# A change to a kernel

A Trainium2 kernel in raw Bass. Each change is traced through the code before it is run; then its result is given, and at the end why.

## The inputs

From the reference program:

~~~python
kernel_name = 'mk_gnn_resnorm_d2_gnn_r8_b2e21c'
~~~

The reference program's inputs, by name, type and shape:

~~~text
x: float32 [12500, 128]
src: int32 [212500]
dst: int32 [212500]
edge_type_8: int32 [212500]
edge_weight: float32 [212500]
L0_gnn_W_msg: float32 [128, 128]
L0_gnn_b_msg: float32 [128]
L0_gnn_W_out: float32 [128, 128]
L0_gnn_b_out: float32 [128]
L1_gnn_w1: float32 [8, 128, 128]
L1_gnn_sl1: float32 [128, 128]
L1_gnn_b1: float32 [128]
L1_gnn_w2: float32 [8, 128, 128]
L1_gnn_sl2: float32 [128, 128]
L1_gnn_b2: float32 [128]
~~~

## The kernel

This version passes the check below. Parts that the changes do not touch are left out, as marked.

~~~python
from contextlib import ExitStack
import concourse.bass as bass
from concourse import mybir
P = 128
F32 = mybir.dt.float32
I32 = mybir.dt.int32
ALU = mybir.AluOpType
ACT = mybir.ActivationFunctionType
AX = mybir.AxisListType.X
UNROLL = 4
RING = 2 * UNROLL
TPG = 8
HALF = TPG // 2
GROUP = TPG * P
ROWS = 104
NO_NODE = float(1 << 20)
ROW = 1079
HALVES = 2
LAG_TRIM = 2
MOST = 80
LN_EPS = 1e-5
class Block:
    def __init__(self, b, first, u, ring=UNROLL, late=0):
        self.b = b
        self.n = b + first
        self.u = u % ring
        self.late = late
class At:
    def __init__(self, s, u):
        self.s = s
        self.u = u
        self.static = isinstance(s, int)
    def block(self, behind, count, first=0):
        if self.static and not 0 <= self.s + self.u - behind < count:
            return None
        return Block(self.s + (self.u - behind), first, self.u - behind)
    def group(self, q, per_step, count, first=0):
        g = self.s * per_step + (self.u * per_step + q)
        if self.static and not 0 <= g < count:
            return None
        return Block(g, first, self.u * per_step + q, RING, 1)
def pipeline(eng, emit, steps, full):
    lo = -(-(full[0] + UNROLL) // UNROLL)
    hi = max(full[1] // UNROLL, lo)
    for s in range(lo * UNROLL):
        emit(At(s - s % UNROLL, s % UNROLL))
    if hi > lo:
        with eng.Fori(lo, hi) as i:
            for u in range(UNROLL):
                emit(At(i * UNROLL, u))
    for s in range(hi * UNROLL, steps):
        emit(At(s - s % UNROLL, s % UNROLL))
def need(eng, sem, value):
    if isinstance(value, int) and value <= 0:
        return
    eng.wait_ge(sem, value)
def build(nc, x, src, dst, edge_type, edge_weight, W_msg, b_msg, W_out, b_out,
          w1, sl1, b1, w2, sl2, b2, out):
    N, D = x.shape
    E = src.shape[0]
    R = w1.shape[0]
    assert D == P
    BLOCKS = -(-N // P)
    NP = BLOCKS * P
    TAIL = N - (BLOCKS - 1) * P
    GROUPS = -(-(-(-E // GROUP)) // RING) * RING
    EXTRA = -(-BLOCKS // RING) * RING
    SLOTS = -(-(GROUPS + EXTRA) // ROWS) * ROWS
    CHUNKS = SLOTS // ROWS
    assert GROUPS == 2 * ROWS and UNROLL % 2 == 0
    LAG = -(-(GROUPS // 2 * P - N) // P)
    HALF0 = (1, 0, 0)
    PAIR = RING // UNROLL
    TRIMMED = -(-E // ROW)
    SIDE = -(-TRIMMED // HALVES)
    FULL = E // ROW
    COUNT = (GROUPS, TRIMMED, TRIMMED)
    FIRST = (0, GROUPS, GROUPS + TRIMMED)
    LAGS = (LAG, LAG_TRIM, LAG_TRIM)
    RD = R * D
    H = RD // 2
    ctx = ExitStack()
    with ctx:
        def sb(name, shape, dt=F32):
            return ctx.enter_context(nc.sbuf_tensor(name, shape, dt))
        def sem(name):
            return ctx.enter_context(nc.semaphore(name))
        def ring_sems(name, n):
            return [sem(f"{name}{i}") for i in range(n)]
        msg_table = nc.dram_tensor("msg_table", (N, D), F32, kind="Internal").ap()
        rel_tables = [nc.dram_tensor(f"rel_table{i}", (NP * R, D), F32, kind="Internal").ap()
                      for i in range(2)]
        x1_dram = nc.dram_tensor("x1_dram", (NP, D), F32, kind="Internal").ap()
        kind_line = nc.dram_tensor("kind_line", (NP + P,), F32, kind="Internal").ap()
        agg = sb("agg", [P, NP + P])
        msg_index = sb("msg_index", [P, SLOTS, TPG], I32)
        rel_index = sb("rel_index", [P, SLOTS, TPG], I32)
# ... lines 98 to 100 left out
        unfit_sb = sb("unfit_sb", [1, 1], I32)
        ident = sb("ident", [P, P])
        columns = sb("columns", [P, P])
        ones = sb("ones", [P, P])
# ... lines 105 to 134 left out
        picked = sb("picked", [P, RD])
        kind_of = sb("kind_of", [P, BLOCKS])
        chosen = sb("chosen", [P, 2, R])
        low2 = sb("low2", [SIDE, HALVES])
# ... lines 139 to 151 left out
        before = sb("before", [P, P])
        quads = rows[0:ROWS, 0:RING // 2, :, :].rearrange("p u t (n f) -> p (u t n) f", f=4)
        sorted_dram = nc.dram_tensor("sorted_edges", (SLOTS * GROUP, 4), F32,
                                     kind="Internal").ap()
        member, fill, rank = (picked[:, k * P:k * P + BLOCKS] for k in range(3))
        fill_int = picked[:, 3 * P:3 * P + BLOCKS].bitcast(I32)
        slot = sb("slot", [P, 1], I32)
        slot_f = sb("slot_f", [P, 1])
        quad = sb("quad", [P, 4])
        bank = [ctx.enter_context(nc.psum_tensor(f"bank{i}", [P, 512], F32)) for i in range(8)]
        ps_tab = [bank[0], bank[1]]
        ps_edge = [bank[2], bank[3]]
        ps_a = bank[4]
        ps_t = [bank[6], bank[7]]
        ps_turn = bank[6]
        ps_self = bank[7]
        ps_sheet = [bank[4], bank[5]]
        ps_columns = bank[5][:, 0:P]
        ps_bm = bank[5][:, P:P + D]
        s_const = sem("s_const")
        s_w = sem("s_w")
        s_raw = [ring_sems(f"s_raw{c}", 4) for c in range(2)]
        class LayoutSems:
            def __init__(self, name):
                if name == "lay":
                    self.clear = sem(f"{name}_clear")
                self.dve = sem(f"{name}_dve")
                self.flt = sem(f"{name}_flt")
                self.tr = sem(f"{name}_tr")
                self.te = sem(f"{name}_te")
                self.low = sem(f"{name}_low")
                self.cnt = sem(f"{name}_cnt")
                self.flag = sem(f"{name}_flag")
        lay, lay2 = LayoutSems("lay"), LayoutSems("lay2")
        s_quads = sem("s_quads")
        s_part = sem("s_part")
        s_partuse = sem("s_partuse")
# ... lines 189 to 196 left out
        class NodeSems:
            def __init__(self, name, ln=False, table=False):
# ... lines 199 to 206 left out
                    self.bn = sem(f"{name}_bn")
                    self.mv = sem(f"{name}_mv")
                    self.std = sem(f"{name}_std")
                    self.rstd = sem(f"{name}_rstd")
                    self.norm = sem(f"{name}_norm")
                    self.nst = ring_sems(f"{name}_nst", UNROLL)
                if ln and table:
                    self.t = sem(f"{name}_t")
                if table:
                    self.feat = sem(f"{name}_feat")
                    self.prod = sem(f"{name}_prod")
                    self.tabd = sem(f"{name}_tabd")
                if table and name != "msg":
                    self.own = sem(f"{name}_own")
                    self.taba = sem(f"{name}_taba")
                    self.agg = sem(f"{name}_agg")
                    self.pick = sem(f"{name}_pick")
                    self.joined = sem(f"{name}_joined")
                if table:
                    self.tst = ring_sems(f"{name}_tst", UNROLL)
        msg_sems = NodeSems("msg", table=True)
        node_sems = [NodeSems("n0", ln=True, table=True), NodeSems("n1", table=True),
                     NodeSems("n2", ln=True)]
        s_cut = sem("s_cut")
        s_pool_turn = sem("s_pool_turn")
        s_dve_turn = sem("s_dve_turn")
        s_zero = sem("s_zero")
        s_spread = sem("s_spread")
        class EdgeSems:
            def __init__(self, name):
                self.index = sem(f"{name}_index")
                self.rows = [ring_sems(f"{name}_rows{k}", 2) for k in range(RING)]
                self.hot = sem(f"{name}_hot")
                self.scaled = sem(f"{name}_scaled")
                self.ready = sem(f"{name}_ready")
                self.prod = sem(f"{name}_prod")
                self.added = sem(f"{name}_added")
# ... lines 244 to 260 left out
        IN_ORDER = 2
        LOADS = [1, 3]
        BATCHES = 8
        def load_edges(eng, c):
            if c:
                eng.wait_ge(lay.clear, 1)
            for k, a in enumerate((src, dst, edge_type, edge_weight)):
                left = min(E - c * ROWS * GROUP, ROWS * GROUP)
                full, part = divmod(left, GROUP)
                at, done = c * ROWS * GROUP, 0
# ... lines 271 to 279 left out
        def load_sorted(eng):
            for c in range(CHUNKS):
                need(eng, lay2.tr, BATCHES * c)
                eng.dma_start(quads, sorted_dram[c * ROWS * GROUP:(c + 1) * ROWS * GROUP, :]
                              .rearrange("(p n) f -> p n f", p=ROWS)).then_inc(s_quads, 16)
        def dve_layout(sems, chunks, sorted_edges):
            link = [0]
            def linked(ins):
                ins.then_inc(sems.dve, 1)
                link[0] += 1
                nc.vector.wait_ge(sems.dve, link[0])
            f_src, f_rel, f_place = (a[0:ROWS, :] for a in flt)
            for c in range(chunks):
# ... lines 293 to 302 left out
                linked(nc.vector.tensor_reduce(out=low[:, c:c + 1], in_=e_dst, axis=AX,
                                               op=ALU.min))
                linked(nc.vector.tensor_scalar(low[:, c:c + 1], low[:, c:c + 1], float(N), None,
                                               ALU.min))
                need(nc.vector, sems.tr, BATCHES * c - 4)
                linked(nc.vector.tensor_scalar(f_place, e_dst, low[:, c:c + 1], None,
                                               ALU.subtract))
                need(nc.vector, sems.tr, BATCHES * c - 2)
                if not sorted_edges:
                    linked(nc.vector.tensor_scalar(f_rel, f_place, float(P), None, ALU.is_ge))
                    linked(nc.vector.tensor_reduce(out=beyond[:, c:c + 1], in_=f_rel, axis=AX,
                                                   op=ALU.add))
                    linked(nc.vector.tensor_tensor(out=early[:, c:c + 1], in0=low[:, c:c + 1],
                                                   in1=least[:, c:c + 1], op=ALU.is_lt))
                    nc.vector.wait_ge(s_raw[c][2], 16 * LOADS[c])
                nc.vector.scalar_tensor_tensor(out=f_rel, in0=e_src, scalar=float(R), in1=e_type,
                                               op0=ALU.mult, op1=ALU.add).then_inc(sems.flt, 1)
            nc.vector.wait_ge(sems.low, 1)
            ins = nc.vector.tensor_copy(base_row[0:1, 0:chunks * ROWS],
                                        bank[0][0:1, 0:chunks * ROWS])
            if not sorted_edges:
                nc.vector.wait_ge(sems.cnt, 1)
                ins = nc.vector.tensor_scalar(fault[0:1, 0:1], bank[1][0:1, 0:1],
                                              float(E - GROUPS * GROUP), None, ALU.add)
            ins.then_inc(sems.flag, 1)
        def pe_layout(sems, chunks, sorted_edges):
# ... lines 329 to 374 left out
        EP = max(d for d in range(1, P + 1) if E % d == 0)
        TILES = E // EP
        PARTS = -(-TILES // GROUP)
        while TILES % PARTS:
            PARTS += 1
        PT = TILES // PARTS
# ... lines 381 to 396 left out
        def dve_sort():
            v = nc.vector
            links = [0]
            def linked(ins):
                ins.then_inc(s_link, 1)
                links[0] += 1
                v.wait_ge(s_link, links[0])
# ... lines 404 to 408 left out
            for n in range(2 * PARTS):
# ... lines 410 to 431 left out
                with v.Fori(0, PT) as t:
                    step = [0]
                    def then(ins):
                        ins.then_inc(s_link, 1)
                        step[0] += 1
                        v.wait_ge(s_link, t * each + (first + step[0]))
                    col = bass.ds(t, 1)
                    then(v.tensor_scalar(member[0:EP, :], columns[0:EP, 0:BLOCKS],
# ... lines 440 to 461 left out
        def pe_sort():
            p = nc.tensor
            for n in range(2 * PARTS):
# ... lines 465 to 472 left out
                with p.Fori(0, PT) as t:
# ... lines 474 to 476 left out
                    p.matmul(bank[1][:, 0:BLOCKS], ones[0:EP, :], member[0:EP, :],
                             start=True, stop=True).then_inc(s_ranked, 1)
        def pool_sort():
            g = nc.gpsimd
# ... lines 481 to 491 left out
        def pass_waits(eng, sem):
            eng.sem_inc(sem, 1)
        def rows_in(st):
            return TAIL if isinstance(st.b, int) and st.b == BLOCKS - 1 else P
        def span(st, n=P):
            if isinstance(st.b, int):
                return slice(st.b * P, st.b * P + n)
            return bass.ds(st.b * P, n)
        def loaded(st):
            return (st.n - st.u + UNROLL) * (16 // UNROLL)
        IDX_LEAD = 3
        EARLY = RING
        def group_cols(a, st, lead):
            return a[:, at_index(st.b + lead), :]
        def at_index(b, size=1):
            return slice(b, b + size) if isinstance(b, int) else bass.ds(b, size)
        def tiles_in(layer, st):
            if layer or st.late:
                return TPG
            return min(TPG, -(-(E - st.b * GROUP) // P))
        def gathered(st, h):
            full = (st.n - st.u + RING * (1 + st.late)) * (16 * HALF // RING)
            if st.late or h == 0:
                return full
            last = Block(GROUPS - 1, 0, GROUPS - 1, RING)
            if last.n <= st.n and last.u == st.u:
                full -= 16 * (TPG - tiles_in(0, last))
            return full
        def act_index(layer, sems, step, lead, first):
            table_index = msg_index if layer == 0 else rel_index
            for q in range(PAIR):
# ... lines 523 to 532 left out
        def act_ready(layer, sems, st):
            tiles = tiles_in(layer, st)
            nc.scalar.wait_ge(sems.hot, st.n + 1)
            for h in range(2):
                if layer == 0:
                    nc.scalar.wait_ge(sems.scaled, st.n * 2 + (h + 1))
                    v = rows[:, st.u, h * HALF:min((h + 1) * HALF, tiles), :]
                    nc.scalar.activation(v, v, ACT.Relu).then_inc(sems.ready, 1)
                else:
                    nc.scalar.wait_ge(sems.rows[st.u][h], gathered(st, h))
                    nc.scalar.sem_inc(sems.ready, 1)
# ... lines 544 to 569 left out
        def early_gathers():
            nc.gpsimd.wait_ge(lay.te, 2)
            for g in range(EARLY):
                if g == RING // 2:
                    nc.gpsimd.wait_ge(lay.te, BATCHES * IN_ORDER)
                    nc.gpsimd.wait_ge(lay.flag, 1)
                static_gather(0, g)
# ... lines 577 to 594 left out
        def act_convert(g):
            for h in range(2):
                i = 2 * g + h
                nc.scalar.wait_ge(s_turned, i + 1)
                need(nc.scalar, s_product, i - 1)
                nc.scalar.activation(sheet_feat[:, h, :], ps_t[h][:, :], ACT.Copy
                                     ).then_inc(s_feat, 1)
        def dve_group(layer, sems, st, lead, spots=place):
# ... lines 603 to 627 left out
        def dve_add(sems, st, lead, bases=base_row):
            k = st.u % 2
            base = nc.vector.value_load(bases[0:1, at_index(st.b + lead)], min_val=0,
                                        max_val=N)
            nc.vector.wait_ge(sems.prod, st.n + 1)
            need(nc.vector, sems.added, st.n)
            window = agg[:, bass.ds(base, P)]
            nc.vector.tensor_tensor(out=window, in0=window, in1=ps_edge[k][:, 0:P],
                                    op=ALU.add).then_inc(sems.added, 1)
        def pe_group(layer, sems, st):
            k = st.u % 2
            tiles = tiles_in(layer, st)
            for h in range(2):
                nc.tensor.wait_ge(sems.ready, st.n * 2 + (h + 1))
                for j in range(min(HALF, tiles - h * HALF)):
                    t = h * HALF + j
                    tile = rows[:, st.u, t, :]
                    ins = nc.tensor.matmul(ps_edge[k][:, 0:P], tile,
                                           onehot[:, k, t, :], start=t == 0, stop=t == tiles - 1)
            ins.then_inc(sems.prod, 1)
        def edge_step(eng, layer, sems, at, groups, lead, first):
            steps = groups // PAIR
            if eng is nc.scalar:
# ... lines 651 to 656 left out
            for q in range(PAIR):
# ... lines 658 to 664 left out
                elif st is not None:
                    if eng is nc.scalar:
                        act_ready(layer, sems, st)
                    elif eng is nc.gpsimd:
                        pool_gather(layer, sems, st, at.block(0, steps, first // PAIR))
                    elif eng is nc.tensor:
                        pe_group(layer, sems, st)
        def edge_loop(eng, layer, sems, groups, lead, first):
            steps = groups // PAIR
            pipeline(eng, lambda at: edge_step(eng, layer, sems, at, groups, lead, first),
                     steps + (eng is nc.vector), (1, steps - IDX_LEAD))
        QUAD = 4
        SHEET = QUAD * P
        SHEETS = -(-N // SHEET)
        CUT = (N - (SHEETS - 1) * SHEET) // QUAD
# ... lines 680 to 683 left out
        ZERO = -(-(NP + P) // SHEETS)
        def parts(st):
            return CUT if isinstance(st.b, int) and st.b == SHEETS - 1 else P
        def move_sheet(eng, st, slot, dram, load, semaphores):
            r = parts(st)
            runs = [(0, r)] if r % 16 == 0 else [(0, r // 16 * 16), (r // 16 * 16, r)]
            for n, (p0, p1) in enumerate(runs):
                if p0 == p1:
                    continue
                far = dram[at_index(st.b * SHEET + p0 * QUAD, (p1 - p0) * QUAD), :].rearrange(
                    "(p u) d -> p (u d)", u=QUAD)
                side = slot[p0:p1, st.u, :]
                to, of = (side, far) if load else (far, side)
                eng.dma_start(to, of).then_inc(semaphores[st.u] if n == 0 else s_cut, 16)
        def load_sheet(eng, st):
            need(eng, msg_sems.xuse, st.n - UNROLL + 1)
            move_sheet(eng, st, sheet_in, x, True, msg_sems.xin)
        def message_table(eng):
            s = msg_sems
            def emit(at):
                st = at.block(0, SHEETS)
                if eng is nc.sync and st is not None:
# ... lines 706 to 708 left out
                    eng.wait_ge(s.tabd, st.n + 1)
                    move_sheet(eng, st, sheet_out, msg_table, False, s.tst)
                if eng is nc.tensor and st is not None:
                    r = parts(st)
# ... lines 713 to 716 left out
                    for u in range(QUAD):
                        ins = eng.transpose(ps_t[st.u % 2][:, u * P:u * P + r],
                                            sheet_in[0:r, st.u, u * D:(u + 1) * D],
                                            ident[0:r, 0:r])
                    ins.then_inc(s.xuse, 1)
                if eng is nc.scalar and st is not None:
                    eng.wait_ge(s.xuse, st.n + 1)
                    need(eng, s.prod, st.n - 1)
                    w = slice(0, parts(st))
                    to, of = (a.rearrange("p (u n) -> p u n", u=QUAD)[:, :, w]
                              for a in (sheet_feat[:, st.u % 2, :], ps_t[st.u % 2][:, :]))
                    eng.activation(to, of, ACT.Copy).then_inc(s.feat, 1)
                    piece = agg[:, st.b * ZERO:min((st.b + 1) * ZERO, NP + P)]
                    eng.activation(piece, ones[:, 0:1].to_broadcast([P, piece.shape[1]]), ACT.Copy,
                                   scale=0.0).then_inc(s_zero, 1)
# ... lines 732 to 739 left out
                if eng is nc.tensor and st is not None:
# ... lines 741 to 743 left out
                    for u in range(QUAD):
                        ins = eng.matmul(ps_sheet[st.u % 2][0:r, u * D:(u + 1) * D],
                                         sheet_feat[:, st.u % 2, u * P:u * P + r], wm[:, :],
                                         start=True, stop=True)
                    ins.then_inc(s.prod, 1)
                    if st.b == FIT_FROM + FIT_BEATS * HALVES + 1:
# ... lines 750 to 752 left out
        PRODUCTS = (3, 0)
        LAST_STAGE = (4, 1, 2)
        LAST_TRIM = (6, 3, 2)
        LOAD_AHEAD = 2
        def batch_end(st):
            return st.u == UNROLL - 1 or (isinstance(st.b, int) and st.b == BLOCKS - 1)
        def short_batch(st):
            return batch_end(st) and st.u < UNROLL - 1
        def batch(st):
            size = (st.u + 1) * P
            if isinstance(st.b, int):
                return slice((st.b - st.u) * P, (st.b - st.u) * P + size)
            return bass.ds((st.b - st.u) * P, size)
        OTHER_BANKS = (BLOCKS - 2, BLOCKS - 1)
        def table_banks(layer, st, trim):
            return ps_edge if trim and st.b == OTHER_BANKS[layer] else ps_tab
        def table_free(eng, layer, sems, st, trim):
            before = st.n
            if trim and st.b == OTHER_BANKS[layer]:
                before = 0
            elif trim and st.b == OTHER_BANKS[layer] + 1:
                before = st.n - 1
            need(eng, sems.taba, before)
            need(eng, sems.tabd, before)
            if trim:
                need(eng, sems.pick, PICKS * before - 1)
            if st.u == 0:
                need(eng, sems.own, st.n)
            if batch_end(st) and not (trim and short_batch(st)):
                need(eng, sems.agg, st.n - st.u)
        def act_start(layer, sems, st):
            nc.scalar.activation(agg[:, batch(st)], ps_self[:, 0:(st.u + 1) * P],
                                 ACT.Identity, bias=br[layer][:, :]
                                 ).then_inc(sems.agg, st.u + 1)
        def act_first(layer, sems, st, trim):
            if st is not None:
                k = st.u % 2
                if trim:
                    groups = PAIR * (st.b + LAGS[layer]) + HALF0[layer]
                    nc.scalar.wait_ge(edge_main.added, min(groups, COUNT[layer]) + FIRST[layer])
                if layer == 1:
                    table_free(nc.scalar, layer, sems, st, trim)
                    nc.scalar.activation(feat[:, st.u, :], agg[:, span(st)], ACT.Relu
                                         ).then_inc(sems.feat, 1)
                else:
                    need(nc.scalar, sems.xuse, st.n)
                    nc.scalar.activation(sums[:, k, :], agg[:, span(st)],
                                         ACT.Copy if layer == 0 else ACT.Relu
                                         ).then_inc(sems.sums, 1)
        def act_nodes(layer, stage, trim):
            sems = node_sems[layer]
            if trim:
                act_first(layer, sems, stage(0), trim)
            st = stage(PRODUCTS[layer] + 3) if trim and layer < 2 else None
            if st is not None and batch_end(st):
                nc.scalar.wait_ge(sems.joined, st.n + 1)
                act_start(layer, sems, st)
            st = stage(PRODUCTS[layer] + 1) if layer < 2 else None
            if st is not None:
                nc.scalar.wait_ge(sems.prod, st.n + 1)
                need(nc.scalar, sems.tst[st.u], loaded(st) - 16)
                nc.scalar.activation(tab[:, st.u, H:RD], table_banks(layer, st, trim)[1][:, :],
                                     ACT.Copy
                                     ).then_inc(sems.taba, 1)
                if batch_end(st) and not trim:
                    nc.scalar.wait_ge(sems.own, st.n + 1)
                    act_start(layer, sems, st)
            st = stage(3) if layer == 0 else None
            if st is not None:
                nc.scalar.wait_ge(sems.t, st.n + 1)
                table_free(nc.scalar, layer, sems, st, trim)
                nc.scalar.activation(feat[:, st.u, :], ps_turn[:, 0:P], ACT.Copy
                                     ).then_inc(sems.feat, 1)
            if not trim:
                act_first(layer, sems, stage(0), trim)
            st = stage(1)
            if st is not None and layer != 1:
                k = st.u % 2
                nc.scalar.wait_ge(sems.mv, st.n + 1)
                need(nc.scalar, sems.rstd, st.n - 1)
                nc.scalar.activation(std[:, k, :], mv[:, k, 1:2], ACT.Sqrt, bias=eps[:, :]
                                     ).then_inc(sems.std, 1)
        def pe_own(layer, sems, st, trim):
            own = feat[:, 0:st.u + 1, :].rearrange("p u n -> p (u n)")
            nc.tensor.matmul(ps_self[:, 0:(st.u + 1) * P], ws[layer][:, :], own, start=True,
                             stop=not trim).then_inc(sems.own, st.u + 1)
        def pe_nodes(layer, stage, trim):
            sems = node_sems[layer]
            st = stage(0) if layer != 1 else None
            if st is not None:
                k = st.u % 2
                nc.tensor.wait_ge(sems.sums, st.n + 1)
                if layer == 0:
                    ins = nc.tensor.matmul(ps_a[:, 0:D], sums[:, k, :], wo[:, :], start=True,
                                           stop=True)
                else:
                    ins = nc.tensor.transpose(ps_a[:, 0:D], sums[:, k, :], ident[:, :])
                ins.then_inc(sems.a, 1)
            st = stage(2) if layer == 0 else None
            if st is not None:
                nc.tensor.wait_ge(sems.norm, st.n + 1)
                nc.tensor.transpose(ps_turn[:, 0:P], normed[:, st.u, :], ident[:, :]
                                    ).then_inc(sems.t, 1)
            st = stage(PRODUCTS[layer]) if layer < 2 else None
            if st is not None:
                nc.tensor.wait_ge(sems.feat, st.n + 1)
                for h in range(2):
                    ins = nc.tensor.matmul(table_banks(layer, st, trim)[h][:, :],
                                           feat[:, st.u, :],
                                           wr[layer][:, h * H:(h + 1) * H], start=True, stop=True)
                ins.then_inc(sems.prod, 1)
                if batch_end(st) and not (trim and short_batch(st)):
                    pe_own(layer, sems, st, trim)
            st = stage(PRODUCTS[layer] + 2) if trim and layer < 2 else None
            if st is not None and batch_end(st):
                if short_batch(st):
                    nc.tensor.wait_ge(sems.agg, st.n - st.u)
                    pe_own(layer, sems, st, trim)
                nc.tensor.wait_ge(sems.pick, PICKS * (st.n + 1))
                for u in range(st.u + 1):
                    b = st.b - st.u + u
                    r = TAIL if b == BLOCKS - 1 else P
                    ins = nc.tensor.matmul(ps_self[:, u * P:(u + 1) * P],
                                           own_row_of(b, r), ident[0:r, :],
                                           start=False, stop=u == st.u)
                ins.then_inc(sems.joined, st.u + 1)
        PICKS = 4
        OWN_ROWS = 6
        def own_row_of(b, r=P):
            k = b % OWN_ROWS
            return own_row[0:r, k * D:(k + 1) * D]
        def dve_pick(layer, sems, st):
            v, k, done = nc.vector, st.u % 2, PICKS * st.n
            if layer == 0:
                v.wait_ge(s_kind, 16 * (st.n + 1))
            v.tensor_scalar(chosen[:, k, :], columns[:, 0:R], kind_of[:, st.b:st.b + 1], None,
                            ALU.is_equal).then_inc(sems.pick, 1)
            v.wait_ge(sems.pick, done + 1)
            for h in range(2):
                if h:
                    v.wait_ge(sems.taba, st.n + 1)
                part = slice(h * R // 2, (h + 1) * R // 2)
                v.tensor_tensor(
                    out=picked[:, h * H:(h + 1) * H].rearrange("p (r e) -> p r e", r=R // 2),
                    in0=table_banks(layer, st, True)[h][:, :].rearrange(
                        "p (r e) -> p r e", r=R // 2),
                    in1=chosen[:, k, part].unsqueeze(2).to_broadcast([P, R // 2, D]),
                    op=ALU.mult).then_inc(sems.pick, 1)
        def dve_own_row(sems, st):
            need(nc.vector, sems.joined, st.n - OWN_ROWS + 1)
            nc.vector.wait_ge(sems.pick, PICKS * st.n + 3)
            nc.vector.tensor_reduce(out=own_row_of(st.b),
                                    in_=picked[:, :].rearrange("p (r e) -> p e r", r=R), axis=AX,
                                    op=ALU.add).then_inc(sems.pick, 1)
        def dve_table(layer, sems, stage, trim):
            st = stage(PRODUCTS[layer] + 1) if layer < 2 else None
            if st is not None:
                nc.vector.wait_ge(sems.prod, st.n + 1)
                need(nc.vector, sems.tst[st.u], loaded(st) - 16)
                nc.vector.tensor_copy(tab[:, st.u, 0:H], table_banks(layer, st, trim)[0][:, :]
                                      ).then_inc(sems.tabd, 1)
                if trim:
                    dve_pick(layer, sems, st)
        def dve_nodes(layer, stage, trim):
            sems = node_sems[layer]
            if not trim:
                dve_table(layer, sems, stage, trim)
            st = stage(2) if layer != 1 else None
            if st is not None:
                k = st.u % 2
                nc.vector.wait_ge(sems.std, st.n + 1)
                nc.vector.reciprocal(rstd[:, k, :], std[:, k, :]).then_inc(sems.rstd, 1)
                nc.vector.wait_ge(sems.rstd, st.n + 1)
# ... lines 926 to 931 left out
            if trim:
                dve_table(layer, sems, stage, trim)
            st = stage(1) if layer != 1 else None
            if st is not None:
                k = st.u % 2
                nc.vector.wait_ge(sems.a, st.n + 1)
                value = ps_a[:, 0:D]
                if layer == 0:
                    value = ps_a[:, D:2 * D]
                    nc.vector.tensor_tensor(out=value, in0=ps_a[:, 0:D], in1=bo[:, :], op=ALU.add
                                            ).then_inc(sems.z, 1)
                    nc.vector.wait_ge(sems.z, st.n + 1)
                nc.vector.wait_ge(sems.xin[st.u], loaded(st))
                need(nc.vector, sems.norm, st.n - 1)
                nc.vector.scalar_tensor_tensor(
                    out=y[:, k, :], in0=value, scalar=0.0, in1=xin[:, st.u, :],
                    op0=ALU.max, op1=ALU.add).then_inc(sems.xuse, 1)
                nc.vector.wait_ge(sems.xuse, st.n + 1)
                nc.vector.bn_stats(stats[:, k, :], y[:, k, :]).then_inc(sems.bn, 1)
                nc.vector.wait_ge(sems.bn, st.n + 1)
                pass_waits(nc.vector, s_dve_turn)
                nc.vector.bn_aggr(mv[:, k, :], stats[:, k, :]).then_inc(sems.mv, 1)
            st = stage(PRODUCTS[layer] + 1) if trim and layer < 2 else None
            if st is not None:
                dve_own_row(sems, st)
        def sync_nodes(layer, stage, trim):
            sems = node_sems[layer]
            st = stage(-LOAD_AHEAD * (PAIR if trim else 1)) if layer != 1 else None
            if st is not None:
                r = rows_in(st) if layer == 0 else P
                need(nc.sync, sems.xuse, st.n - UNROLL + 1)
                nc.sync.dma_start(xin[0:r, st.u, :], (x if layer == 0 else x1_dram)[span(st, r), :]
                                  ).then_inc(sems.xin[st.u], 16)
            st = stage(PRODUCTS[layer] + 1) if layer < 2 else None
            if st is not None:
                nc.sync.wait_ge(sems.tabd, st.n + 1)
                nc.sync.wait_ge(sems.taba, st.n + 1)
                table = rel_tables[layer].rearrange("(n r) d -> n (r d)", r=R)
                nc.sync.dma_start(table[span(st), :], tab[:, st.u, :]).then_inc(sems.tst[st.u], 16)
            st = stage(2) if layer != 1 else None
            if st is not None:
                nc.sync.wait_ge(sems.norm, st.n + 1)
                r = P if layer == 0 else rows_in(st)
                to = x1_dram if layer == 0 else out
                nc.sync.dma_start(to[span(st, r), :], normed[0:r, st.u, :]
                                  ).then_inc(sems.nst[st.u], 16)
        def node_step(eng, layer, stage, trim=False):
            run = {nc.scalar: act_nodes, nc.tensor: pe_nodes, nc.vector: dve_nodes,
                   nc.sync: sync_nodes}.get(eng)
            if run is not None:
                run(layer, stage, trim)
        def half_stage(layer, half):
            def stage(j):
                b, odd = divmod(half - HALF0[layer] - j, PAIR)
                b -= LAGS[layer]
                return Block(b, 0, b) if not odd and 0 <= b < BLOCKS else None
            return stage
        def node_loop(eng, layer):
            last = LOAD_AHEAD + LAST_STAGE[layer]
            pipeline(eng, lambda at: node_step(
                eng, layer, lambda j: at.block(LOAD_AHEAD + j, BLOCKS)), BLOCKS + last,
                (last, BLOCKS - 1))
        def half_rows(c):
            return min(SIDE, TRIMMED - c * SIDE)
        def slot_of(k, c, kind=F32):
            a = slots[k][0:half_rows(c), :]
            return a if kind == F32 else a.bitcast(kind)
        def load_half(eng, c, k, a, beyond=0):
            at, full = c * SIDE * ROW, min(FULL - c * SIDE, SIDE)
            done = 0
            for m in (full // 16 * 16, full % 16):
# ... lines 1003 to 1013 left out
        FIT_FROM = 4
        FIT_BEATS = 7
        def blank_tail(k, value):
            return nc.vector.memset(slots[k].bitcast(I32)[96:half_rows(1), :], value)
        def sync_fit(eng):
            eng.wait_ge(lay.tr, BATCHES * IN_ORDER)
            load_half(eng, 0, 0, dst, 1)
            load_half(eng, 0, 1, src)
            eng.wait_ge(s_pads, 1)
            load_half(eng, 1, 2, dst, 1)
            load_half(eng, 1, 3, src)
        fit_links = [0]
        def dve_fit(n):
            v = nc.vector
            def linked(ins):
                ins.then_inc(s_fit, 1)
                fit_links[0] += 1
                v.wait_ge(s_fit, fit_links[0])
# ... lines 1032 to 1056 left out
            if k == FIT_BEATS - 1:
                linked(v.tensor_reduce(out=faults[0:r, c, 0:1], in_=misfit[:, 0:ROW], axis=AX,
                                       op=ALU.add))
                return
            held_all = bank[3][0:r, :]
            def piece(at):
                w = min(512, ROW - at)
                return slice(at, at + w), held_all[:, 0:w]
            def held_dst(at):
                part, held = piece(at)
                linked(v.tensor_copy(held, d[:, part]))
            def step_of(at):
                part, held = piece(at)
                linked(v.tensor_tensor(out=steps[:, part],
                                       in0=d[:, part.start + 1:part.stop + 1], in1=held,
                                       op=ALU.subtract))
            def differs(at):
                part, held = piece(at)
                linked(v.tensor_tensor(out=held, in0=e[:, part], in1=held, op=ALU.not_equal))
            def excess(at):
                part, held = piece(at)
                linked(v.scalar_tensor_tensor(out=held, in0=held, scalar=-1.0,
                                              in1=steps[:, part], op0=ALU.add, op1=ALU.add))
            def misfits(at):
                part, held = piece(at)
                linked(v.tensor_tensor(out=misfit[:, part], in0=held, in1=steps[:, part],
                                       op=ALU.mult))
# ... lines 1084 to 1104 left out
        FIT_LINKS = HALVES * (3 * 5 + 3)
        ps_fit = bank[2]
        def pe_fit():
            nc.tensor.wait_ge(s_fit, FIT_LINKS)
            for c in range(HALVES):
                r = half_rows(c)
                nc.tensor.matmul(ps_fit[0:1, 0:4], ones[0:r, 0:1], faults[0:r, c, :],
                                 start=c == 0, stop=c == HALVES - 1)
            for c in range(HALVES):
                r = half_rows(c)
                at = 8 + c * SIDE
                ins = nc.tensor.matmul(ps_fit[0:1, at:at + r], low2[0:r, c:c + 1],
                                       ident[0:r, 0:r], start=True, stop=True)
            ins.then_inc(s_fitted, 1)
        def dve_verdict(linked):
            v = nc.vector
            v.wait_ge(s_fitted, 1)
            v.tensor_copy(base2[0:1, 0:TRIMMED], ps_fit[0:1, 8:8 + TRIMMED])
            linked(v.tensor_reduce(out=fault[0:1, 1:2], in_=ps_fit[0:1, 0:4], axis=AX,
                                   op=ALU.add))
            linked(v.tensor_tensor(out=fault[0:1, 1:2], in0=fault[0:1, 1:2],
                                   in1=low2[0:1, 0:1], op=ALU.add))
            linked(v.tensor_tensor(out=fault[0:1, 1:2], in0=fault[0:1, 1:2],
                                   in1=fault[0:1, 0:1], op=ALU.add))
            v.tensor_scalar(unfit_sb[0:1, 0:1], fault[0:1, 1:2], float(GROUPS * GROUP // 2),
                            None, ALU.min).then_inc(s_verdict, 1)
        KINDS, MIXED, PACKED = STAGES_DONE = (1, 2, 3)
        STAGES = len(STAGES_DONE)
        KIND_BITS = 4
        DEPTH = (ROW - 1).bit_length()
        SHORT = MOST.bit_length()
        BUILD_KIND, BUILD_PACK = 0, DEPTH + 1
        BEATS = DEPTH + SHORT + 2
        PIECE = 2 * P
# ... lines 1139 to 1141 left out
        def trim_beats(step):
            if 3 <= step < 9:
                return [(0, 2 * (step - 3)), (0, 2 * (step - 3) + 1)]
            if 10 <= step < 26 and step % 2 == 0:
                return [(0, DEPTH + 1 + (step - 10) // 2)]
            if 30 <= step < 30 + 2 * BEATS and step % 2 == 0:
                return [(1, (step - 30) // 2)]
            return []
        TURNS = {26: (0, 0), 28: (0, 1), 72: (1, 0), 74: (1, 1)}
        RELOAD = 14
        LINES_FROM = 8
        def dve_trim(step):
            v = nc.vector
            def linked(ins):
                ins.then_inc(s_trim, 1)
                trim_links[0] += 1
                v.wait_ge(s_trim, trim_links[0])
# ... lines 1159 to 1230 left out
        def dve_unpack(step):
            v = nc.vector
            def linked(ins):
                ins.then_inc(s_trim, 1)
                trim_links[0] += 1
                v.wait_ge(s_trim, trim_links[0])
# ... lines 1237 to 1242 left out
            def tiled(a):
                return a.rearrange("p (j g) -> p j g", j=HALF)
# ... lines 1245 to 1249 left out
            linked(v.scalar_tensor_tensor(out=spot, in0=tiled(high), scalar=-float(P),
                                          in1=tiled(word), op0=ALU.mult, op1=ALU.add))
            linked(v.tensor_scalar(rel_index[:, groups, tiles].rearrange("p g j -> p j g"),
                                   tiled(high), -1.0, 0.0, ALU.add, ALU.max))
            linked(v.tensor_scalar(word, high, 0.0, NO_NODE, ALU.is_equal, ALU.mult))
            linked(v.tensor_tensor(out=spot, in0=spot, in1=tiled(word), op=ALU.add))
            v.sem_inc(s_unpacked, 1)
        def pe_trim(step):
            c, h = TURNS[step]
            r = half_rows(c)
            n = list(TURNS).index(step)
            nc.tensor.wait_ge(s_stage, STAGES * c + PACKED)
            nc.tensor.wait_ge(edge_main.added, step * PAIR)
            for j in range(HALF):
                t = h * HALF + j
                ins = nc.tensor.transpose(ps_edge[1][:, j * r:(j + 1) * r],
                                          slot_of(3, c)[:, t * P:(t + 1) * P], ident[0:r, 0:r])
            ins.then_inc(s_laid, 1)
            nc.tensor.wait_ge(s_unpacked, n + 1)
        def sync_trim(eng, step):
# ... lines 1270 to 1288 left out
            b = step - LAG - 1
            if 0 <= b < BLOCKS:
                r = TAIL if b == BLOCKS - 1 else P
                eng.wait_ge(s_line, 16 * min(2 * b + 5, TRIMMED))
                need(eng, s_kind, 16 * b)
                eng.dma_start(kind_of[0:r, b:b + 1],
                              kind_line[b * P:b * P + r].rearrange("(p n) -> p n", n=1)
                              ).then_inc(s_kind, 16)
        def fused_edges(eng, layer, step, q):
            first, groups = FIRST[layer], COUNT[layer]
            spots, bases = (place2, base2) if layer else (place, base_row)
            g = step * PAIR + q
            st = Block(g, first, first + g, RING) if g < groups else None
            if eng is nc.gpsimd:
                if st is not None and (layer or g >= EARLY):
                    static_gather(layer, g)
            elif eng is nc.vector:
                if st is not None:
                    dve_group(layer, edge_main, st, 0, spots)
                if 0 < g <= groups:
                    dve_add(edge_main, Block(g - 1, first, first + g - 1, RING), 0, bases)
                if layer == 0 and q and step in TURNS:
                    dve_unpack(step)
# ... lines 1312 to 1327 left out
        def fused_loop(eng, layer):
            halves = PAIR * (BLOCKS - 1 + LAGS[layer]) + HALF0[layer] + LAST_TRIM[layer] + 1
            steps = -(-(COUNT[layer] if eng is nc.gpsimd else halves) // PAIR)
            for s in range(steps):
                for q in range(PAIR):
                    fused_edges(eng, layer, s, q)
                    node_step(eng, layer, half_stage(layer, s * PAIR + q), True)
                if layer == 0 and eng is nc.vector:
                    dve_trim(s)
                if layer == 0 and eng is nc.sync:
                    sync_trim(eng, s)
        def all_stored(eng, ring, blocks=BLOCKS):
            for u in range(UNROLL):
                eng.wait_ge(ring[u], 16 * len(range(u, blocks, UNROLL)))
        def tables_ready(eng, layer):
            if layer == 0:
                all_stored(eng, msg_sems.tst, SHEETS)
                need(eng, s_cut, 32 if CUT % 16 else 0)
            else:
                all_stored(eng, node_sems[layer - 1].tst)
        def layers(eng, unfit):
            def before_edges(layer, trim=False):
                if eng is nc.gpsimd:
                    tables_ready(eng, layer)
                    if layer == 1 and trim:
                        eng.wait_ge(s_unpacked, len(TURNS))
                if eng is nc.vector and layer:
                    eng.wait_ge(node_sems[layer - 1].agg, BLOCKS)
            def before_nodes(layer):
                if eng is nc.sync and layer == 2:
                    all_stored(eng, node_sems[0].nst)
            with eng.If(unfit == 0):
                for layer in range(3):
                    before_edges(layer, True)
                    before_nodes(layer)
                    fused_loop(eng, layer)
            with eng.If(unfit != 0):
                for layer in range(3):
                    before_edges(layer)
                    if eng is not nc.sync:
                        first = layer * (GROUPS + EXTRA)
                        edge_loop(eng, layer, edge_main, GROUPS, 0, first)
                        eng.wait_ge(edge_main.added, first + GROUPS)
                        edge_loop(eng, layer, edge_main, EXTRA, GROUPS, first + GROUPS)
                        eng.wait_ge(edge_main.added, first + GROUPS + EXTRA)
                    before_nodes(layer)
                    if eng is not nc.gpsimd:
                        node_loop(eng, layer)
        def window_check(eng):
            eng.wait_ge(s_verdict, 1)
            return eng.value_load(unfit_sb[0:1, 0:1], min_val=0, max_val=GROUPS * GROUP)
# ... lines 1379 to 1386 left out
        WEIGHTS = 16 * (len(weights) + len(rel_weights))
        @block.sync
        def _(eng):
            load_edges(eng, 0)
            load_edges(eng, 1)
            for b in range(UNROLL):
                load_sheet(eng, Block(b, 0, b))
            for to, a in rel_weights:
                eng.dma_start(to, a).then_inc(s_w, 16)
            sync_fit(eng)
            message_table(eng)
# ... lines 1398 to 1400 left out
            layers(eng, unfit)
            for ring in (node_sems[0].tst, node_sems[0].nst, node_sems[1].tst, node_sems[2].nst):
                all_stored(eng, ring)
        @block.gpsimd
        def _(eng):
            eng.iota(columns[:, :], [[1, P]], base=0, channel_multiplier=0,
                     allow_small_or_imprecise_dtypes=True)
            eng.iota(least[:, :], [[ROWS * P // 2, IN_ORDER]], base=P // 2 - LAG * P,
                     channel_multiplier=P // 2, allow_small_or_imprecise_dtypes=True)
            eng.iota(least2[:, :], [[SIDE * P // 2, HALVES]], base=P - LAG_TRIM * P,
                     channel_multiplier=P // 2, allow_small_or_imprecise_dtypes=True)
            eng.memset(kind_of[:, :], 0.0)
            eng.memset(fewest[:, :], float(ROW - GROUP)).then_inc(s_const, 1)
            eng.memset(ones[:, :], 1.0)
            eng.memset(eps[:, :], LN_EPS)
            eng.memset(ident[:, :], 0.0).then_inc(s_const, 1)
            eng.wait_ge(s_const, 2)
            eng.affine_select(out=fewest[:, :], in_=fewest[:, :], compare_op=ALU.is_ge, fill=0.0,
                              base=FULL - 1, pattern=[[-SIDE, HALVES]], channel_multiplier=-1)
            eng.affine_select(out=ident[:, :], in_=ident[:, :], compare_op=ALU.not_equal,
                              fill=1.0, base=0, pattern=[[-1, P]], channel_multiplier=1)
            eng.affine_select(out=before[:, :], in_=ones[:, :], compare_op=ALU.is_ge,
# ... lines 1423 to 1435 left out
        def _(eng):
            eng.wait_ge(s_const, 3)
            dve_layout(lay, IN_ORDER, False)
            message_table(eng)
            unfit = window_check(eng)
            with eng.If(unfit != 0):
                dve_sort()
                dve_layout(lay2, CHUNKS, True)
                eng.wait_ge(lay2.te, BATCHES * CHUNKS)
                eng.wait_ge(lay2.flag, 1)
# ... lines 1446 to 1454 left out
        def _(eng):
            eng.wait_ge(s_const, 3)
            pe_layout(lay, IN_ORDER, False)
            eng.wait_ge(s_w, WEIGHTS)
            message_table(eng)
            unfit = window_check(eng)
            with eng.If(unfit != 0):
                pe_sort()
                pe_layout(lay2, CHUNKS, True)
            layers(eng, unfit)
        @block.scalar
        def _(eng):
            for to, a in weights:
                eng.dma_start(to, a).then_inc(s_w, 16)
            act_layout(lay, IN_ORDER)
            message_table(eng)
            unfit = window_check(eng)
            with eng.If(unfit != 0):
                act_layout(lay2, CHUNKS)
            eng.wait_ge(s_w, WEIGHTS)
            layers(eng, unfit)
_INS = ['x', 'src', 'dst', 'edge_type_8', 'edge_weight', 'L0_gnn_W_msg', 'L0_gnn_b_msg',
        'L0_gnn_W_out', 'L0_gnn_b_out', 'L1_gnn_w1', 'L1_gnn_sl1', 'L1_gnn_b1', 'L1_gnn_w2',
        'L1_gnn_sl2', 'L1_gnn_b2']
def kernel(**inputs):
# ... lines 1480 to 1485 left out
    for name in _INS:
        a = _np.ascontiguousarray(inputs[name])
        arrays[f"in_{name}_dram"] = a
        args.append(nc.dram_tensor(f"in_{name}_dram", a.shape, _mybir.dt.from_np(a.dtype),
                                   kind="ExternalInput").ap())
    args.append(nc.dram_tensor("out_0_dram", inputs["x"].shape, _mybir.dt.float32,
# ... lines 1492 to 1496 left out
~~~

## The check

Each version is built for the chip and then run in the instruction-level simulator with its race detector on. The run must end, and the outputs must be finite and agree with the reference within bounds. A version can fail by a data race, a semaphore race, a deadlock, NaN or inf, wrong values, a read of memory that it has not written, or a refusal by the build. The simulator fills memory that was never written with NaN and refuses most reads of bytes that still belong to an earlier tile.

## Change 1, to the kernel above

~~~diff
--- before.py
+++ after.py
@@ -167,6 +167,9 @@
         ps_self = bank[7]
         ps_sheet = [bank[4], bank[5]]
         ps_columns = bank[5][:, 0:P]
+        THREE = 3
+        ps_join3 = bank[6][:, P:(1 + THREE) * P]
+        ps_join1 = bank[4][:, 2 * P:3 * P]
         ps_bm = bank[5][:, P:P + D]
         s_const = sem("s_const")
         s_w = sem("s_w")
@@ -222,6 +225,7 @@
                     self.agg = sem(f"{name}_agg")
                     self.pick = sem(f"{name}_pick")
                     self.joined = sem(f"{name}_joined")
+                    self.mixed = sem(f"{name}_mixed")
                 if table:
                     self.tst = ring_sems(f"{name}_tst", UNROLL)
         msg_sems = NodeSems("msg", table=True)
@@ -805,7 +809,7 @@
                 act_first(layer, sems, stage(0), trim)
             st = stage(PRODUCTS[layer] + 3) if trim and layer < 2 else None
             if st is not None and batch_end(st):
-                nc.scalar.wait_ge(sems.joined, st.n + 1)
+                nc.scalar.wait_ge(sems.own, st.n + 1)
                 act_start(layer, sems, st)
             st = stage(PRODUCTS[layer] + 1) if layer < 2 else None
             if st is not None:
@@ -835,7 +839,7 @@
         def pe_own(layer, sems, st, trim):
             own = feat[:, 0:st.u + 1, :].rearrange("p u n -> p (u n)")
             nc.tensor.matmul(ps_self[:, 0:(st.u + 1) * P], ws[layer][:, :], own, start=True,
-                             stop=not trim).then_inc(sems.own, st.u + 1)
+                             stop=True).then_inc(sems.own, st.u + 1)
         def pe_nodes(layer, stage, trim):
             sems = node_sems[layer]
             st = stage(0) if layer != 1 else None
@@ -869,12 +873,12 @@
                     nc.tensor.wait_ge(sems.agg, st.n - st.u)
                     pe_own(layer, sems, st, trim)
                 nc.tensor.wait_ge(sems.pick, PICKS * (st.n + 1))
+                need(nc.tensor, sems.mixed, st.n - st.u)
                 for u in range(st.u + 1):
                     b = st.b - st.u + u
                     r = TAIL if b == BLOCKS - 1 else P
-                    ins = nc.tensor.matmul(ps_self[:, u * P:(u + 1) * P],
-                                           own_row_of(b, r), ident[0:r, :],
-                                           start=False, stop=u == st.u)
+                    to = ps_join3[:, u * P:u * P + r] if u < THREE else ps_join1[:, 0:r]
+                    ins = nc.tensor.transpose(to, own_row_of(b, r), ident[0:r, 0:r])
                 ins.then_inc(sems.joined, st.u + 1)
         PICKS = 4
         OWN_ROWS = 6
@@ -904,6 +908,20 @@
             nc.vector.tensor_reduce(out=own_row_of(st.b),
                                     in_=picked[:, :].rearrange("p (r e) -> p e r", r=R), axis=AX,
                                     op=ALU.add).then_inc(sems.pick, 1)
+        def dve_join(sems, st):
+            nc.vector.wait_ge(sems.agg, st.n + 1)
+            nc.vector.wait_ge(sems.joined, st.n + 1)
+            first = (st.b - st.u) * P
+            three = min((st.u + 1) * P, THREE * P)
+            if st.b == BLOCKS - 1:
+                three = min(three, st.u * P + TAIL)
+            v = agg[:, first:first + three]
+            ins = nc.vector.tensor_tensor(out=v, in0=v, in1=ps_join3[:, 0:three], op=ALU.add)
+            if st.u >= THREE:
+                ins.then_inc(sems.mixed, THREE)
+                v = agg[:, first + THREE * P:first + (THREE + 1) * P]
+                ins = nc.vector.tensor_tensor(out=v, in0=v, in1=ps_join1, op=ALU.add)
+            ins.then_inc(sems.mixed, 1 if st.u >= THREE else st.u + 1)
         def dve_table(layer, sems, stage, trim):
             st = stage(PRODUCTS[layer] + 1) if layer < 2 else None
             if st is not None:
@@ -954,6 +972,9 @@
             st = stage(PRODUCTS[layer] + 1) if trim and layer < 2 else None
             if st is not None:
                 dve_own_row(sems, st)
+            st = stage(PRODUCTS[layer] + 3) if trim and layer < 2 else None
+            if st is not None and batch_end(st):
+                dve_join(sems, st)
         def sync_nodes(layer, stage, trim):
             sems = node_sems[layer]
             st = stage(-LOAD_AHEAD * (PAIR if trim else 1)) if layer != 1 else None
@@ -1353,6 +1374,8 @@
                         eng.wait_ge(s_unpacked, len(TURNS))
                 if eng is nc.vector and layer:
                     eng.wait_ge(node_sems[layer - 1].agg, BLOCKS)
+                    if trim:
+                        eng.wait_ge(node_sems[layer - 1].mixed, BLOCKS)
             def before_nodes(layer):
                 if eng is nc.sync and layer == 2:
                     all_stored(eng, node_sems[0].nst)
~~~

### Trace

1. The hunks in order.
 - Names: `ps_join3` is bank 6, columns 128:512. `ps_join1` is bank 4, columns 256:384. `THREE` is 3.
 - `NodeSems` gains `mixed` for n0 and n1.
 - `act_nodes`: the trimmed `act_start` waits on `own` instead of `joined`.
 - `pe_own`: `stop=True`, so the group in `ps_self` (bank 7) closes at once.
 - `pe_nodes`: the join waits on `mixed`. It becomes fp32 transposes of `own_row` into banks 6 and 4, no longer accumulating matmuls into bank 7.
 - New `dve_join` adds those banks into `agg` and increments `mixed`.
 - `dve_nodes`: `dve_join` runs at stage `PRODUCTS+3`, last in the half.
 - `before_edges`: the Vector engine also waits for `mixed >= BLOCKS` in the trimmed branch.

2. Half schedule, layer 0. `half_stage` gives block b stage j at half 1+2(b+LAG)+j. Call j the offset of block b. At even offsets of b the even stages of neighbours run: at offset 4, stage 2 of b+1 and stage 0 of b+2; at offset 6, stage 2 of b+2 and stage 0 of b+3. At offset 5, stage 3 of b+1 and stage 1 of b+2 run. With b=3 (u=3, a batch end), the join is at offset 5, and `act_start` and `dve_join` are at offset 6.

3. `act_start` on `own`. For b=3 the wait is `own >= 4`, and `pe_own` adds 4 at stage 3. Bank 7 then holds only the own product. Can the next `pe_own` overwrite it early? ScalarE's `table_free` has `need(eng, sems.agg, st.n - st.u)` at a batch end, and TensorE waits on the resulting `feat`. The short batch waits on `agg` directly. Bank 7 is therefore ordered.

4. Values and shapes of the join. `own_row_of(b, r)` is [r,128] in SBUF, and the transpose gives [128,r] fp32 in PSUM; identity [r,r] fits. For a full batch u=0,1,2 land at bank 6 columns 128, 256 and 384, and u=3 in `ps_join1`. `dve_join` adds columns 0:384 of `ps_join3` to `agg[:, first:first+384]`, then the fourth block. In the short last batch of two, `three` becomes 128+TAIL, exactly what was written. Each add has one PSUM operand and one SBUF operand, which VectorE allows. The old sum own + bias + picked row is reproduced.

5. Semaphore `mixed`. Batch 0 adds 3 then 1; the join of b=7 needs `st.n - st.u` = 4. All increments come from VectorE, and 4 is reached only with both adds complete. A short batch adds `st.u + 1`, so the total is BLOCKS. `joined` still rises by `st.u + 1`.

6. Deadlock? `dve_join(3)` at offset 6 waits on `agg >= 4` (ScalarE, same half) and `joined >= 4` (TensorE, offset 5). TensorE's join needs `pick >= 16`, made by `dve_own_row(3)` at offset 4. ScalarE in offset 6 first needs `xuse` from stage 1 of block 5 and the adds through that half, both earlier in VectorE's program. The last half is covered: `LAST_TRIM` is 6 for layer 0 and 3 for layer 1, equal to `PRODUCTS+3`. No cycle appears.

7. Who reads `agg` afterwards? `dve_add` of the next layer follows the new `mixed >= BLOCKS`, and `act_first` there waits on `added`, which follows those adds. `own_row` reuse waits on `joined`, raised after the transposes have read it. In layer 1 neither `ps_a` nor `ps_turn` is used; layer 2's `ps_a` comes after `added`, hence after `mixed`. The address ordering of SBUF data closes.

8. Bank 6 at the join. Could the transposes meet ScalarE reading `ps_turn`? At offset 5 TensorE first does stage 3 of block b+1, whose `nc.tensor.wait_ge(sems.feat, st.n + 1)` proves that ScalarE has read `ps_turn` for b+1. ScalarE's next read waits on `sems.t` of a later transpose. The write side is safe against ScalarE.

9. Bank 6 at `dve_join`. Does anything keep TensorE's next `ps_turn` write away from this read? At offset 6 VectorE's order is: normalisation of b+2, table copy and picks of b+1, `dve_own_row` of b+1, then `dve_join(b)`. The `ps_turn` transpose for b+2 waits only on `sems.norm >= st.n + 1`, an increment ahead of `dve_join` in VectorE's program (the increment itself is in left-out lines, but its consumer is printed). `dve_join` waits for `agg` and `joined`, neither of which follows that transpose. With b=3, the turn of block 5 writes bank 6 columns 0:128 while the add may read columns 128:512. The sole `mixed` wait on TensorE is in the next batch's join. The two accesses have no order.

10. ScalarE's side of bank 6: its read for b+2 at offset 7 needs `tabd`, `taba` and `pick >= 4(b+2)-1`, all met before `dve_own_row(b+1)`, hence before `dve_join(b)`. So that read is also unordered with the add.

11. Bank 4 at the join. At offset 5 TensorE's fourth transpose writes columns 256:384. At the same offset VectorE's stage 1 of b+2 reads `ps_a[:, 0:D]` and writes `ps_a[:, D:2*D]`, after waiting on `sems.a` from offset 4. TensorE's join waits are `feat` of b+1, `pick` of b (offset 4) and the preceding batch's `mixed`. None follows stage 1 of b+2, and stage 1 waits for no `joined`. For b=3, `value = ps_a[:, D:2 * D]` for block 5 and the transpose into `ps_join1` may run together. Both engines come to these after their edge work of that half, so overlap in time is plausible.

12. Bank 4 at `dve_join`: stage 0 of b+3 at offset 6 writes `ps_a[:, 0:D]` after `sums`, which depends on `xuse` of b+2 from offset 5. That too is unordered with the read of `ps_join1`.

13. Do disjoint columns excuse these? The Trainium skill's PSUM page says that two engines touching one bank and quadrant at once collide even at disjoint columns, and that guarding must be by bank and quadrant. All these accesses span the 128 partitions, so every quadrant is shared.

14. In the earlier version the printed ordering kept these banks apart: bank 4 passed between TensorE and VectorE through `xuse` and `sums`, bank 6 between TensorE and ScalarE through `t` and `feat`, and the join sat in bank 7, which only ScalarE read. The change adds a third user of bank 6 and an extra TensorE write in bank 4 without matching waits.

15. Weighing. Values, shapes and counts close, and no hang is found. Steps 9 to 12 leave bank pairs unordered, first met in layer 0 at the first full batch, with bank 4 at offset 5 before bank 6 at offset 6. The forecast is a race reported as a PSUM bank conflict. The residual chance of passing is that disjoint columns are not reported.

Verdict before the run: it fails with a data race (chance of passing: 33 in 100).

### Result

The version failed with a data race.

~~~text
PsumBankConflict: PSUM bank conflict (core 0): PE WRITE(bank4) and the earlier DVE READ(bank4) both use PSUM bank 4, partitions 0-31, and nothing orders them: the earlier instruction is DVE instruction #720 and engine PE is only synchronized with DVE instructions through #717.
Prior Instruction I-28140 : DVE TensorScalarPtr wait:S[n0_norm]>=4 out=[dt.float32@y_set+128:[[256, 128], [1, 128]]] in=[dt.float32@bank4_set+128:[[512, 128], [1, 128]], 0, dt.float32@xin_set+128:[[512, 128], [1, 128]]] op0=AluOpType.max reverse0=False op1=AluOpType.add reverse1=False apply_transpose=False is_tensor_scalar_addr=False is_scalar_tensor_tensor=True is_tensor_tensor_scan=False negate_second_output=False  update:S[n0_xuse]++1
Current Instruction I-54085 :  PE Matmult out=[dt.float32@bank4_set+256:[[512, 128], [1, 128]]] in=[dt.float32@ident_set:[[128, 128], [1, 128]], dt.float32@place_set+2048:[[2496, 128], [1, 128]]] start_tensor_calc=True stop_tensor_calc=True is_transpose=True tile_size=(128, 128) tile_position=(0, 0)  update:S[n0_joined]+=4
~~~

## Trying a fix

Step 11 found it: DVE #720 is block 5's stage 1, reading `ps_a`, while TensorE, synchronized only through #717, transposes into `ps_join1`, also bank 4. The join must wait for `n0_xuse` 6. Steps 9, 10 and 12 require waits on `mixed` before the later turn and stage 0 writes.

~~~diff
--- before.py
+++ after.py
@@ -847,4 +847,6 @@
                 k = st.u % 2
                 nc.tensor.wait_ge(sems.sums, st.n + 1)
+                if trim and layer == 0:
+                    need(nc.tensor, sems.mixed, (st.n - 2) // UNROLL * UNROLL)
                 if layer == 0:
                     ins = nc.tensor.matmul(ps_a[:, 0:D], sums[:, k, :], wo[:, :], start=True,
@@ -856,4 +858,6 @@
             if st is not None:
                 nc.tensor.wait_ge(sems.norm, st.n + 1)
+                if trim:
+                    need(nc.tensor, sems.mixed, (st.n - 1) // UNROLL * UNROLL)
                 nc.tensor.transpose(ps_turn[:, 0:P], normed[:, st.u, :], ident[:, :]
                                     ).then_inc(sems.t, 1)
@@ -875,4 +879,6 @@
                 nc.tensor.wait_ge(sems.pick, PICKS * (st.n + 1))
                 need(nc.tensor, sems.mixed, st.n - st.u)
+                if layer == 0 and st.u >= THREE:
+                    nc.tensor.wait_ge(sems.xuse, min(st.n + 3, BLOCKS))
                 for u in range(st.u + 1):
                     b = st.b - st.u + u
~~~

For b=3 the join waits for `xuse` 6, then blocks 5 and 6 wait for `mixed` 4 before writing banks 6 and 4. ScalarE's turn read follows through `t`. VectorE reaches stage 1 and `dve_join` using only TensorE work from earlier halves or edge work in the same half, so no wait cycle appears. The final count is reachable. Left-out users of these banks remain the main risk, which looks small. Chance of passing: 86 in 100.

The patched version passed the check.

The run confirms that, with these waits, the check finds no race or deadlock and the values agree; the patched version was not run on a chip. The patch cures the fault and keeps the early `act_start` on `own` and the separate add. It gives up the overlap of TensorE's writes with stage 1 and `dve_join`. The `mixed` hunks were not tested alone, so the need for each is not proven by a run.

## Why change 1 failed

The deciding rule is that two engines must be ordered whenever they touch one PSUM bank and quadrant, whatever the columns. It comes from the message and from the Trainium skill's PSUM page, which also says that such a write and read collide on silicon, so on a chip an overlap would raise `PSUM_COLLISION` and could give wrong data (not run). Before the change the join wrote bank 7, which stage 1 never touches.

The trace in hindsight. Step 11 decided it.

Step 10's "also unordered" rests on left-out lines: if ScalarE's hidden part of `fused_edges` runs `act_ready` there, its `hot` wait may already order that read after the add. Steps 9 and 12 hold on the printed waits, but no run shows them failing; the patched version orders both pairs through `mixed`.

Step 15's doubt whether disjoint columns are reported is settled: columns 128:256 against 256:384 were.

To carry over. When a change parks a new result in spare columns of a PSUM bank that other engines use, list every access to that bank and quadrant and find the wait that orders each cross-engine pair; disjoint columns give no protection.
